# A change to a kernel

A Trainium2 kernel in raw Bass. Each change is traced through the code before it is run; then its result is given, and at the end why.

## The inputs

The reference program's inputs, by name, type and shape:

~~~text
L0_attn_x: float32 [8, 256, 128]
L0_attn_w_kv_down: float32 [128, 128]
L0_attn_w_kv_up: float32 [128, 2048]
L0_attn_w_q: float32 [128, 1024]
L0_attn_w_out: float32 [1024, 128]
L0_ffn_Wqkv: float32 [6, 128, 3072]
L0_ffn_q_scale: float32 [6, 64]
L0_ffn_k_scale: float32 [6, 64]
L0_ffn_Wo: float32 [6, 1024, 128]
L0_ffn_ln_g: float32 [6, 128]
L0_ffn_ln_b: float32 [6, 128]
L0_ffn_W1: float32 [6, 128, 682]
L0_ffn_b1: float32 [6, 682]
L0_ffn_W2: float32 [6, 341, 128]
L0_ffn_b2: float32 [6, 128]
~~~

## The kernel

This version passes the check below. Parts that the changes do not touch are left out, as marked.

~~~python
import itertools
from contextlib import ExitStack
import numpy as np
import concourse.bass as bass
from concourse import mybir
F32 = mybir.dt.float32
BF16 = mybir.dt.bfloat16
F32R = mybir.dt.float32r
ALU = mybir.AluOpType
ACT = mybir.ActivationFunctionType
AX_X = mybir.AxisListType.X
ds = bass.ds
P = 128
NB, T = 8, 256
TT = T // P
DEPTH = 6
H, D = 16, 64
G, HG = 4, 4
HD = H * D
GW = HG * D
STEPS = NB * G
WIN = 32
LN_EXP = "natural_log_exp_and_others"
INNER = P * 4 * 2 // 3
CW = [P, P, INNER - 2 * P]
PAIRS = NB // 2
# ... lines 27 to 34 left out
KEYS = 2 * WIN
TILES = P // WIN
UNITS = DEPTH * NB
# ... lines 38 to 44 stand in the diff
Q1, Q2, K1, K2, LG, LB, B2, BA, BG, NPAR = 0, 1, 2, 3, 4, 5, 6, 7, 10, 13
CONST = {}
_at = 0
for _name, _n in (("ident", P), ("mask_causal", 3 * P), ("mask_local", 4 * KEYS), ("blk", P),
# ... lines 49 to 52 left out
def constants():
    c = np.zeros((P, NCONST), np.float32)
    def put(name, a):
        at, n = CONST[name]
# ... lines 57 to 78 left out
    scale = base[:, None] ** ((pos[None, :] - T // 2) / (WIN // 2)).astype(np.float64)
# ... lines 80 to 83 left out
def build(nc, x, w_kv_down, w_kv_up, w_q, w_out, Wqkv, q_scale, k_scale, Wo, ln_g, ln_b, W1, b1, W2, b2, const, out):
    with ExitStack() as ctx:
        def sb(name, shape, dt=F32):
            return ctx.enter_context(nc.sbuf_tensor(name, shape, dt))
        def sem(name):
            return ctx.enter_context(nc.semaphore(name))
        consts = sb("consts", [P, NCONST])
        def con(name):
            at, n = CONST[name]
            return consts[:, at:at + n]
        ident = con("ident")
# ... lines 95 to 97 left out
        xs = sb("xs", [P, NB, T + 1])
        attn = sb("attn", [P, NB, T])
        xh = sb("xh", [P, NB, T])
# ... lines 101 to 107 left out
        wo = sb("wo", [P, HD // P, P])
        w1 = sb("w1", [P, 2 * INNER])
        w2 = sb("w2", [P, 3, P])
# ... lines 111 to 113 left out
        gain = sb("gain", [P, 2])
        gate_bias = sb("gate_bias", [P, 3])
        out_bias = sb("out_bias", [P, 4])
# ... lines 117 to 127 left out
        x_rows = zqk[:, 0:2, :, :, :].rearrange("p g a b t -> p (g a b t)").rearrange("p (n c) -> p n c", c=P)
        xn_rows = v_sb[:, 0, :, :].rearrange("p a t -> p (a t)").rearrange("p (n c) -> p n c", c=P)
# ... lines 130 to 132 left out
        spread = probs_t.rearrange("p h c -> p (h c)")[:, 0:HG * TILES * KEYS].rearrange("p (h s c) -> p h s c", h=HG, s=TILES)
# ... lines 134 to 137 left out
        yt = sb("yt", [P, HD // P, T])
        xc = sb("xc", [P, T])
        xc2 = sb("xc2", [P, T])
        ln_v = sb("ln_v", [P, T])
        rstd = sb("rstd", [P, T])
        gate = sb("gate", [P, 3, 2 * T])
        hid = sb("hid", [P, 3, 2 * T])
        tiny = sb("tiny", [P, 2])
# ... lines 146 to 149 left out
        pair_bank = ctx.enter_context(nc.psum_tensor("pair_bank", [P, 2, 512], F32))
        bank = [pair_bank[:, 0, :], pair_bank[:, 1, :]] + [ctx.enter_context(nc.psum_tensor(f"bank{i}", [P, 512], F32)) for i in range(2, 8)]
        B_T, B_M, B_X = bank[2], bank[3], bank[6]
        both = pair_bank[:, :, 0:4 * KEYS].rearrange("p a (k r) -> p a k r", r=KEYS)
        B_S, B_Q, B_K, B_Y, B_N = bank[:4], bank[4], bank[5], bank[6], bank[7]
        names = """const_in x_in small_in wkv_down_in wqk_in wv_in wo_in out_dma
# ... lines 156 to 162 stand in the diff
            scores_done top_ready shifted raised sum_ready part_ready weights_ready turned spread_ready lpv_done lyt_ready
            wo_in0 wo_in1 wo_in2 wo_in3 lwo_done lres_done xc_done xc_ready xc_squared var_done ln_var rstd_ready xh_raw xh_ready
            w1_gate_in w1_up_in w2_in gate_done gate_ready gelu_done up_done hid_ready mlp_done mlp_res""".split()
        S = {n: sem(n) for n in names}
        def after(eng, name, value):
            if not (isinstance(value, int) and value <= 0):
                eng.wait_ge(S[name], value)
# ... lines 170 to 181 left out
        def last_batch(step, ph, slot):
            for g in range(G):
                step(ph, NB - 1, ("s2", "post"), g, 1)
                slot(g - G)
# ... lines 186 to 192 stand in the diff
        def mlp_slot(s, first):
            return s % (2 * G) == first % (2 * G) and first <= s < first + 2 * G * MLPS
# ... lines 195 to 200 stand in the diff
            sp.dma_start(consts[:, :], const).then_inc(S["const_in"], 16)
            sp.dma_start(x_rows[:, :, :], x.rearrange("b (t p) c -> p (b t) c", p=P)).then_inc(S["x_in"], 16)
            sp.dma_start(wdown[:, :], w_kv_down).then_inc(S["wkv_down_in"], 16)
            sp.dma_start(wq, w_q).then_inc(S["wqk_in"], 16)
            sp.dma_start(wk, w_kv_up[:, 0:HD]).then_inc(S["wqk_in"], 16)
            sp.dma_start(wv, w_kv_up[:, HD:2 * HD]).then_inc(S["wv_in"], 16)
            sp.dma_start(wo[:, :, :], w_out.rearrange("(c p) n -> p c n", p=P)).then_inc(S["wo_in"], 16)
            def gate_weights(l):
                sp.dma_start(w1[:, INNER:2 * INNER], W1[ds(l, 1), :, INNER:2 * INNER].rearrange("a p n -> (a p) n")).then_inc(S["w1_gate_in"], 16)
# ... lines 210 to 246 left out
            def slot(s):
# ... lines 248 to 276 left out
                if l:
                    sp.wait_ge(S["gate_done"], 3 * PAIRS * l)
                    gate_weights(l)
                l = layer_begun(s, LAYER + 13)
                if l:
                    sp.wait_ge(S["up_done"], 3 * PAIRS * l)
                    up_weights(l)
                l = layer_begun(s, LAYER + 14)
# ... lines 285 to 291 stand in the diff
            for p in range(PAIRS):
                sp.wait_ge(S["rows_ready"], p + 1)
                b0 = 2 * p
                sp.dma_start(out[b0:b0 + 2, :, :].rearrange("b (t p) c -> p (b t) c", p=P),
                             xn_rows[:, TT * b0:TT * b0 + 2 * TT, :]).then_inc(S["out_dma"], 16)
            sp.wait_ge(S["out_dma"], 16 * PAIRS)
        @block.gpsimd
        def _(pool):
            pool.memset(tiny[:, 0:1], 2.0 ** -64).then_inc(S["tiny_ready"], 1)
# ... lines 301 to 307 left out
            def split_weights(src, g, high, count, done):
# ... lines 309 to 311 left out
                pool.tensor_tensor(w_low[:, :, cols], src[:, :, cols], w_high[:, :, cols].bitcast(F32), ALU.subtract).then_inc(S[done], 1)
# ... lines 313 to 315 left out
            def rotated(m, parity, idx, prod, mark):
                pool.wait_ge(S[prod], m + 1)
                after(pool, "zn_ready", m - 1)
                for half in range(2):
                    a = pool.tensor_tensor(z_raw[:, parity, idx, half, :], rot_u[:, idx, half, :], rot_v[:, idx, 1 - half, :], ALU.add)
# ... lines 321 to 326 stand in the diff
                    pool.wait_ge(S["bound_ready"], s + 4)
                    after(pool, f"z_in{(s + 1) % G}", 16 * 2 * HG * ((s + 1) // G + 1))
                    pool.wait_ge(S["k_summed"], s + 4)
                    normalise(s + 3, 1)
                if one:
                    pool.wait_ge(S["k_square"], s + 5)
                    pool.wait_ge(S["q_square"], s + 5)
                    after(pool, "n_done", s + 4)
                    pool.tensor_tensor(sqs[:, :, :], sq[:, :, 0, :], sq[:, :, 1, :], ALU.add).then_inc(S["sums_ready"], 1)
# ... lines 336 to 338 left out
                if one:
                    rotated(s + 4, s % 2, 0, "q_prod", "q_summed")
                for g in range(G):
                    l = layer_begun(s, LAYER - 7 + g)
                    if l:
# ... lines 344 to 352 stand in the diff
                pool.tensor_copy(x_high[:, 0, :], attn[:, i, :]).then_inc(S["cq_high"], 1)
                pool.wait_ge(S["cq_high"], i + 1)
                pool.tensor_tensor(x_low[:, 0, :], attn[:, i, :], x_high[:, 0, :].bitcast(F32), ALU.subtract).then_inc(S["cq_split"], 1)
                pool.wait_ge(S["latent_ready"], i // 2 + 1)
                after(pool, "v_done", G * i)
                pool.tensor_copy(x_high[:, 1, :], xh[:, i, :]).then_inc(S["ck_high"], 1)
                pool.wait_ge(S["ck_high"], i + 1)
                pool.tensor_tensor(x_low[:, 1, :], xh[:, i, :], x_high[:, 1, :].bitcast(F32), ALU.subtract).then_inc(S["ck_split"], 1)
# ... lines 361 to 366 left out
            for i in range(1, NB):
                split_causal(i)
            pool.wait_ge(S["w_in"], 16 * 3)
# ... lines 370 to 376 stand in the diff
            act.preload_act_table_set(LN_EXP)
            flat = xn_rows[:, :, :].rearrange("p a c -> p (a c)")
            act.wait_ge(S["centred"], 1)
            act.activation(xh[:, :, :].rearrange("p a c -> p (a c)"), flat, ACT.Square).then_inc(S["squared"], 1)
            act.wait_ge(S["tiny_ready"], 2)
            act.wait_ge(S["var_sum"], 1)
            act.activation(stats[:, 2, :], stats[:, 1, :], ACT.Ln, bias=tiny[:, 1:2], scale=1.0 / P).then_inc(S["rstd_ln"], 1)
            act.wait_ge(S["rstd_ln"], 1)
            act.activation(stats[:, 3, :], stats[:, 2, :], ACT.Exp, scale=-0.5).then_inc(S["rstd_row"], 1)
# ... lines 386 to 389 left out
            def exps(n, pair):
                for h in (2 * pair, 2 * pair + 1):
                    act.wait_ge(S["nm_ready"], HG * n + h + 1)
                    at = 0
                    for t, (k0, w) in enumerate(SPANS):
                        a = act.activation(probs[:, h, t * P + k0:t * P + k0 + w], B_S[h][:, at:at + w], ACT.Exp,
                                           bias=nm[:, h, t:t + 1], accum_out=rsum[:, h, t:t + 1])
# ... lines 397 to 411 left out
            def causal(ph, b, has, g, odd):
# ... lines 413 to 427 left out
                if late:
                    j, og = i if g else i - 1, (g - 1) % G
# ... lines 430 to 445 left out
            def rotary_scales(l):
                act.activation(par_rot[:, 0:LG], pars[:, 0:LG, ds(l, 1)].rearrange("p n a -> p (n a)"), ACT.Copy)
                act.activation(par_rot[:, LG:LG + 2], pars[:, Q2:LG:2, ds(l, 1)].rearrange("p n a -> p (n a)"), ACT.Copy, scale=-1.0).then_inc(S["rot_par_ready"], 1)
            def rotary_tables(l, idx):
                act.wait_ge(S["rot_par_ready"], l + 1)
                for part, c2 in enumerate((2 * idx + 1, LG + idx)):
                    j = 2 * idx + part
                    for half, c in enumerate((2 * idx, c2)):
                        m = act.activation(tabs[:, j, half, :], con("rot")[:, j * T:(j + 1) * T], ACT.Copy, scale=par_rot[:, c:c + 1])
                m.then_inc(S[("q_tabs_ready", "k_tabs_ready")[idx]], 1)
            def squares(m, done, src, idx, mark):
# ... lines 457 to 462 stand in the diff
                three, four = active(s, 0, GROUPS), active(s, 1, GROUPS + 1)
                normed = g == 0 and active(s, 2 * G, 2 * G + GROUPS)
                if two and s >= 0:
                    values_out(s + 3)
# ... lines 467 to 488 stand in the diff
                if two:
                    m = s + 3
                    act.wait_ge(S["n_done"], m + 1)
                    act.activation(ln_n(m), B_N[:, :].rearrange("p (a t) -> p a t", a=2), ACT.Ln, bias=tiny[:, 0:1], scale=LNS).then_inc(S["ln_done"], 1)
                    act.wait_ge(S["ln_done"], m + 1)
                    after(act, "zn_ready", m)
                    act.activation(rinv(m), ln_n(m), ACT.Exp, scale=-0.5).then_inc(S["rinv_ready"], 1)
# ... lines 496 to 501 left out
                l = layer_begun(s, LAYER - 4)
                if l:
# ... lines 504 to 522 stand in the diff
                        act.wait_ge(S["gate_done"], 3 * p + c + 1)
                        after(act, "hid_ready", 3 * p + c - 2)
# ... lines 525 to 538 stand in the diff
                l = layer_begun(s, LAYER + 10)
                if l:
                    gate_biases(l)
# ... lines 542 to 546 left out
            rotary_tables(0, 1)
            rotary_tables(0, 0)
            middle(act, causal, 0)
# ... lines 550 to 555 stand in the diff
            pe.wait_ge(S["const_in"], 16)
            pe.wait_ge(S["masks_ready"], 3)
            pe.wait_ge(S["xn_ready"], 1)
            for p in range(PAIRS):
# ... lines 560 to 599 left out
            def weigh_values(n, g, pair, odd):
# ... lines 601 to 603 left out
                for h in (2 * pair, 2 * pair + 1):
                    pt_taken(n, h)
                    f = slice(g * GW + h * D, g * GW + (h + 1) * D)
                    rows, at = slice(D * (h % 2), D * (h % 2) + D), T * pair
                    pe.matmul(B_Y[rows, at:at + T], v_sb[:, odd, 0, f], probs_t[:, h, P:3 * P], start=True, stop=True,
                              tile_position=(0, D * (h % 2)), skip_group_check=True)
                    mm = pe.matmul(B_Y[rows, at + P:at + T], v_sb[:, odd, 1, f], probs_t[:, h, 0:P], start=False, stop=True,
# ... lines 611 to 613 left out
            def project_causal(j, bankx, g, src, mark):
                for half in range(2):
                    cols, dst = slice(g * GW + half * P, g * GW + half * P + P), bankx[:, half * T:(half + 1) * T]
                    pe.matmul(dst, w_high[:, j, cols], x_high[:, src, :], start=True, stop=False)
                    pe.matmul(dst, w_low[:, j, cols], x_high[:, src, :], start=False, stop=False)
                    mm = pe.matmul(dst, w_high[:, j, cols], x_low[:, src, :], start=False, stop=True)
                mm.then_inc(S[mark], 1)
            def causal(ph, b, has, g, odd):
                i = b
                s1, s2, post = ("s1" in has), ("s2" in has), ("post" in has)
                last = s2 and not s1
# ... lines 625 to 630 left out
                if post and s2 and g:
                    after(pe, "zq_ready", n1 if s1 else i * G + G)
                if post and s2 and g == 1:
# ... lines 634 to 642 stand in the diff
                    if not s2:
                        pe.wait_ge(S["c_split_done"], g + 1)
                    after(pe, "zk_ready", n1)
# ... lines 646 to 656 left out
                if s1:
# ... lines 658 to 665 left out
                    for t in range(TT):
                        dst, tokens = B_N[:, t * GW:(t + 1) * GW], slice(t * P, (t + 1) * P)
                        pe.matmul(dst, x_high[:, 1, tokens], w_high[:, 2, cols], start=True, stop=False)
                        pe.matmul(dst, x_high[:, 1, tokens], w_low[:, 2, cols], start=False, stop=False)
                        mm = pe.matmul(dst, x_low[:, 1, tokens], w_high[:, 2, cols], start=False, stop=True)
                    mm.then_inc(S["v_done"], 1)
                if last:
                    queries(g)
                if s2:
# ... lines 675 to 680 stand in the diff
                m.then_inc(S["wo_done"], 1)
            def keys(m):
                g, unit = m % G, m // G
                if m == 0:
                    pe.wait_ge(S["zk_ready"], STEPS)
                if g == 0:
                    pe.wait_ge(S["x_split"], unit + 1)
                if m % LAYER < G:
                    pe.wait_ge(S["split_done"], G * (m // LAYER) + g + 1)
                project(m, 1, B_K, g, unit % 2, "lk_done", ("k_prod", "k_square"))
# ... lines 691 to 701 stand in the diff
                pe.wait_ge(S[f"z_in{g}"], 16 * 2 * HG * (unit + 1))
                after(pe, "weights_ready", n)
                for a in range(2):
                    pe.matmul(bank[a][:, 0:4 * KEYS], ident_b[:, :], mask_b["local"][:, :], start=True, stop=True)
                for pair in range(2):
                    for x in range(2):
                        for tile in range(TILES):
                            j = block_of(tile, x)
                            k0, skip = max(WIN * (j - 1), 0), WIN if j == 0 else 0
                            at = (2 * pair + x) * KEYS
                            for a in range(2):
                                rows = slice(D * a, D * a + D)
                                mm = pe.matmul(bank[a][WIN * tile:WIN * tile + WIN, at + skip:at + KEYS], zqk[rows, g, 0, pair, WIN * j:WIN * j + WIN],
# ... lines 715 to 717 left out
            def turn_windows(n):
                pe.wait_ge(S["weights_ready"], n + 1)
                after(pe, "lyt_ready", n)
                for h in range(HG):
                    m = pe.transpose(B_T[:, h * P:(h + 1) * P], scored[:, h % 2, 2 * (h // 2):2 * (h // 2) + 2, :].rearrange("p x r -> p (x r)"), ident)
                m.then_inc(S["turned"], 1)
            def weigh_windows(n, unit, g, odd):
                pe.wait_ge(S["lv_ready"], n + 1)
                pe.wait_ge(S[f"v_late_in{g}"], 32 * (unit + 1))
                pe.wait_ge(S["spread_ready"], n + 1)
                for pair, tile, a in itertools.product(range(2), range(TILES), range(2)):
                    h, t = 2 * pair + a, tile // 2
                    f = slice(g * GW + h * D, g * GW + (h + 1) * D)
                    y = B_T[D * a:D * a + D, T * pair:T * pair + T].rearrange("p (t x s c) -> p t s x c", t=TT, x=2, s=2)
                    mm = pe.matmul(y[:, t, tile % 2, :, :], (v_sb if tile % 2 else v_late)[:, odd, t, f], spread[:, h, tile, :], start=True, stop=True,
                                   tile_position=(0, D * a), skip_group_check=True)
                mm.then_inc(S["lpv_done"], 1)
            def project(m, j, bankx, g, odd, mark, taken):
                for name in taken:
                    after(pe, name, m)
                for half in range(2):
# ... lines 739 to 741 left out
                    mm = pe.matmul(dst, w_high[:, j, cols], x_low[:, odd, :], start=False, stop=True)
                mm.then_inc(S[mark], 1)
            def values(m, g, odd):
# ... lines 745 to 748 left out
                for t in range(TT):
                    dst, tokens = B_N[:, t * GW:(t + 1) * GW], slice(t * P, (t + 1) * P)
                    pe.matmul(dst, x_high[:, odd, tokens], w_high[:, 2, cols], start=True, stop=False)
                    pe.matmul(dst, x_high[:, odd, tokens], w_low[:, 2, cols], start=False, stop=False)
                    mm = pe.matmul(dst, x_low[:, odd, tokens], w_high[:, 2, cols], start=False, stop=True)
                mm.then_inc(S["lv_done"], 1)
            def slot(s):
# ... lines 756 to 758 left out
                if s == 1:
                    pe.wait_ge(S["spread_zero"], 2)
# ... lines 761 to 764 left out
                if one:
                    keys(s + 4)
                if s == 0:
# ... lines 768 to 784 stand in the diff
                    weigh_windows(s - 1, (s - 1) // G, (s - 1) % G, (s - 1) // G % 2)
                for c in range(3):
                    if mlp_slot(s, 13 + c):
                        p = (s - 13 - c) // (2 * G)
                        b = 2 * p % NB
                        if c == 0:
                            pe.wait_ge(S["xh_ready"], 2 * p + 2)
                            after(pe, "mlp_res", p)
                            if p % PAIRS == 0:
                                pe.wait_ge(S["w1_gate_in"], 16 * (p // PAIRS + 1))
# ... lines 795 to 798 left out
                        at = INNER + c * P
# ... lines 800 to 814 left out
                if mlp_slot(s, 20):
# ... lines 816 to 820 left out
                    for c in range(3):
                        mm = pe.matmul(B_M[:, :], w2[0:CW[c], c, :], hid[0:CW[c], c, :], start=(c == 0), stop=(c == 2))
# ... lines 823 to 836 left out
                if g == 3 and active(s, 7, 7 + GROUPS):
# ... lines 838 to 843 left out
                    pe.matmul(B_M[:, 0:T], con("avg"), xc2[:, :], start=True, stop=True).then_inc(S["var_done"], 1)
            first_batch(causal, 0)
            middle(pe, causal, 0)
            for g in range(G):
                causal(0, NB - 1, ("s2", "post"), g, 1)
            turn(causal, 0, ("post",))
# ... lines 850 to 860 stand in the diff
            dve.tensor_copy(ident_b[:, :], ident).then_inc(S["masks_ready"], 1)
            dve.tensor_copy(mask_b["causal"][:, :], con("mask_causal")).then_inc(S["masks_ready"], 1)
            dve.tensor_copy(mask_b["local"][:, :], con("mask_local")).then_inc(S["masks_ready"], 1)
            NT = NB * TT
            dve.wait_ge(S["x_in"], 16)
            dve.tensor_reduce(stats[:, 0, :], x_rows[:, :, :], AX_X, ALU.add).then_inc(S["mean"], 1)
            dve.wait_ge(S["mean"], 1)
            dve.tensor_scalar(stats[:, 1, :], stats[:, 0, :], 1.0 / P, None, ALU.mult).then_inc(S["mean"], 1)
# ... lines 869 to 875 left out
            for p in range(PAIRS):
                dve.wait_ge(S["xnt_done"], p + 1)
                src = bank[p][:, :].rearrange("p (a t) -> p a t", a=2)
# ... lines 879 to 883 left out
            def maxima(n, pair):
                for h in (2 * pair, 2 * pair + 1):
                    dve.wait_ge(S["qk_done"], HG * n + h + 1)
                    at = 0
# ... lines 888 to 907 left out
            def causal(ph, b, has, g, odd):
                i = b
                s1, s2, post = ("s1" in has), ("s2" in has), ("post" in has)
                n, n1 = i * G + g, (i + 1) * G + g
                if s2:
                    maxima(n, 0)
                if late_pair(g, has):
# ... lines 915 to 921 stand in the diff
                    pt_out(n, 0)
                if s1:
# ... lines 924 to 943 left out
            def rotate(m, idx, src, done, taken, mark):
                dve.wait_ge(S[done], m + 1)
                after(dve, taken, m)
                if m % LAYER == 0:
                    dve.wait_ge(S[("q_tabs_ready", "k_tabs_ready")[idx]], m // LAYER + 1)
                src = src[:, :].rearrange("p (a t) -> p a t", a=2)
                dve.tensor_tensor(rot_u[:, idx, :, :], src, tabs[:, 2 * idx, :, :], ALU.mult)
                dve.tensor_tensor(rot_v[:, idx, :, :], src, tabs[:, 2 * idx + 1, :, :], ALU.mult).then_inc(S[mark], 1)
            def split_input(unit, b, odd):
                src = xs[:, b, 0:T]
# ... lines 954 to 959 stand in the diff
            def slot(s):
# ... lines 961 to 986 stand in the diff
                    dve.wait_ge(S["rinv_ready"], s + 4)
                    dve.tensor_scalar(rinv(s + 3), rinv(s + 3), 1e12 / ROOT, None, ALU.min).then_inc(S["bound_ready"], 1)
                if s == 0:
# ... lines 990 to 1001 stand in the diff
                    after(dve, "mlp_res", (s + 8 - LAYER) // (2 * G) + 1)
                    split_input(unit, (s + 8) // G % NB, (s + 8) // G % 2)
# ... lines 1004 to 1014 stand in the diff
                if l:
                    out_biases(l)
            dve.wait_ge(S["latent_ready"], PAIRS)
# ... lines 1018 to 1020 left out
            middle(dve, causal, 0)
            dve.wait_ge(S["v_done"], STEPS)
            split_input(0, 0, 0)
# ... lines 1024 to 1039 stand in the diff
def kernel(**inputs):
    import concourse.bacc as bacc
    from concourse.bass_utils import run_bass_kernel_spmd
# ... lines 1043 to 1056 left out
~~~

## The check

Each version is built for the chip and then run in the instruction-level simulator with its race detector on. The run must end, and the outputs must be finite and agree with the reference within bounds. A version can fail by a data race, a semaphore race, a deadlock, NaN or inf, wrong values, a read of memory that it has not written, or a refusal by the build. The simulator fills memory that was never written with NaN and refuses most reads of bytes that still belong to an earlier tile.

## Change 1, to the kernel above

~~~diff
--- before.py
+++ after.py
@@ -38,7 +38,7 @@
 GROUPS = UNITS * G
 LAYER = NB * G
 MLPS = UNITS // 2
-FIRST, LAST = -4, GROUPS + 14
+FIRST = -4
 def block_of(slot, x):
     return 4 * (slot // 2) + slot % 2 + 2 * x
 PT_ON_DVE, PT_ON_ACT = (1, 3), (0, 2)
@@ -156,7 +156,7 @@
             tiny_ready zeros_ready masks_ready mean centred squared var_sum rstd_ln rstd_row xn_ready xnt_done xt_ready xs_ready
             pars_turned pars_ready c_split_high c_split_done cq_high cq_split ck_high ck_split down_done latent_ready
             q_done k_done zq_ready zk_ready v_done v_ready qk_done nm_ready exp_done rrec_ready pn_ready pt_done pt_dve pt_act pv_done
-            yt_ready wo_done res_done fin_sum fin_done rows_ready""".split()
+            yt_ready wo_done res_done fin_sum fin_done rows_ready rest_sum""".split()
         names += """spread_zero w_in split_high split_done rot_par_ready q_tabs_ready k_tabs_ready gain_ready gate_bias_ready out_bias_ready
             x_high_ready x_split lk_done lq_done lv_done k_prod q_prod k_square q_square sums_ready k_summed q_summed
             n_done ln_done rinv_ready bound_ready zn_ready z_in0 z_in1 z_in2 z_in3 lv_ready v_late_in0 v_late_in1 v_late_in2 v_late_in3
@@ -186,7 +186,7 @@
         def turn(step, ph, has):
             step(ph, NB, has, 0, 0)
         def stream(slot):
-            for s in range(LAST):
+            for s in range(GROUPS):
                 slot(s)
         def active(s, first, last):
             return first <= s < last
@@ -195,6 +195,8 @@
         def layer_begun(s, at):
             l, k = divmod(s - at, LAYER)
             return l + 1 if k == 0 and 0 <= l < DEPTH - 1 else 0
+        W, N, L = UNITS - 1, GROUPS - 1, MLPS - 1
+        UP_BANKS, GATE_BANKS, ROW_BANKS = (0, 1, 4), (3, 2, 5), (5, 7, 7, 0)
         block = ctx.enter_context(nc.Block())
         @block.sync
         def _(sp):
@@ -285,7 +287,7 @@
                 if l:
                     sp.wait_ge(S["mlp_done"], PAIRS * l)
                     down_weights(l)
-            for s in range(FIRST, LAST):
+            for s in range(FIRST, GROUPS):
                 slot(s)
             sp.wait_ge(S["scores_done"], GROUPS)
             sp.dma_start(x_rows[:, :, :], x.rearrange("b (t p) c -> p (b t) c", p=P)).then_inc(S["x_in"], 16)
@@ -321,6 +323,9 @@
                 a.then_inc(S[mark], 1)
             def slot(s):
                 one, two = active(s, -4, GROUPS - 4), active(s, -3, GROUPS - 3)
+                if s == 0:
+                    pool.wait_ge(S["pv_done"], STEPS)
+                    pool.memset(spread[:, :, :, :], 0.0).then_inc(S["spread_zero"], 1)
                 if one:
                     rotated(s + 4, s % 2, 1, "k_prod", "k_summed")
                 if two:
@@ -344,9 +349,6 @@
                         pool.wait_ge(S["w_in"], 16 * 3 * (l + 1))
                         pool.wait_ge(S["lv_done"], s + 4)
                         split_weights(w_qkv, g, "split_high", G * l + g + 1, "split_done")
-                if s == 0:
-                    pool.wait_ge(S["pv_done"], STEPS)
-                    pool.memset(spread[:, :, :, :], 0.0).then_inc(S["spread_zero"], 1)
             def split_causal(i):
                 pool.wait_ge(S["xt_ready"], i // 2 + 1)
                 after(pool, "q_done", G * i)
@@ -370,7 +372,7 @@
             for g in range(G):
                 pool.wait_ge(S["v_done"], STEPS - G + g + 1)
                 split_weights(w_qkv, g, "split_high", g + 1, "split_done")
-            for s in range(FIRST, LAST):
+            for s in range(FIRST, GROUPS):
                 slot(s)
         @block.scalar
         def _(act):
@@ -457,6 +459,38 @@
                 act.wait_ge(S[done], m + 1)
                 after(act, "sums_ready", m)
                 act.activation(sq[:, idx, :, :], src[:, :].rearrange("p (a t) -> p a t", a=2), ACT.Square).then_inc(S[mark], 1)
+            def spread_out(n):
+                act.wait_ge(S["turned"], n + 1)
+                after(act, "lpv_done", n)
+                tiles = B_T.rearrange("p (h s c) -> p h s c", h=HG, s=TILES)
+                for x in range(2):
+                    rows = slice(KEYS * x, KEYS * x + KEYS)
+                    a = act.activation(spread[rows, :, :, WIN * x:WIN * x + WIN], tiles[rows, :, :, :], ACT.Copy)
+                a.then_inc(S["spread_ready"], 1)
+            def deviations(w, src):
+                act.wait_ge(S["var_done"], w + 1)
+                act.activation(ln_v[:, :], src[:, 0:T], ACT.Ln, bias=tiny[:, 1:2]).then_inc(S["ln_var"], 1)
+                act.wait_ge(S["ln_var"], w + 1)
+                after(act, "xh_raw", w)
+                act.activation(rstd[:, :], ln_v[:, :], ACT.Exp, scale=-0.5).then_inc(S["rstd_ready"], 1)
+            def gained(w):
+                act.wait_ge(S["xh_raw"], w + 1)
+                act.activation(xh[:, w % NB, :], xc[:, :], ACT.Identity, bias=gain[:, 1:2], scale=gain[:, 0:1]).then_inc(S["xh_ready"], 1)
+            def xc_squares(w):
+                act.wait_ge(S["xc_ready"], w + 1)
+                after(act, "var_done", w)
+                act.activation(xc2[:, :], xc[:, :], ACT.Square).then_inc(S["xc_squared"], 1)
+            def output_out(n):
+                og = n % G
+                act.wait_ge(S["lpv_done"], n + 1)
+                after(act, "lwo_done", n + 1 - G)
+                act.activation(yt[:, 2 * og:2 * og + 2, :], B_T.rearrange("p (c t) -> p c t", c=2), ACT.Copy).then_inc(S["lyt_ready"], 1)
+            def gelus(p):
+                act.preload_act_table(ACT.Gelu)
+                act.wait_ge(S["gate_ready"], 3 * p + 3)
+                act.activation(gate[:, 0:2, :], gate[:, 0:2, :], ACT.Gelu).then_inc(S["gelu_done"], 1)
+            def last_gelus(p):
+                act.activation(gate[0:CW[2], 2, :], gate[0:CW[2], 2, :], ACT.Gelu).then_inc(S["gelu_done"], 1)
             def slot(s):
                 g = s % G
                 one, two = active(s, -4, GROUPS - 4), active(s, -3, GROUPS - 3)
@@ -467,22 +501,11 @@
                 if s == 1:
                     act.wait_ge(S["spread_zero"], 2)
                 if four:
-                    act.wait_ge(S["turned"], s)
-                    after(act, "lpv_done", s - 1)
-                    tiles = B_T.rearrange("p (h s c) -> p h s c", h=HG, s=TILES)
-                    for x in range(2):
-                        rows = slice(KEYS * x, KEYS * x + KEYS)
-                        a = act.activation(spread[rows, :, :, WIN * x:WIN * x + WIN], tiles[rows, :, :, :], ACT.Copy)
-                    a.then_inc(S["spread_ready"], 1)
+                    spread_out(s - 1)
                 if mlp_slot(s, 17):
                     act.preload_act_table_set(LN_EXP)
                 if normed:
-                    w = (s - 8) // G
-                    act.wait_ge(S["var_done"], w + 1)
-                    act.activation(ln_v[:, :], B_M[:, 0:T], ACT.Ln, bias=tiny[:, 1:2]).then_inc(S["ln_var"], 1)
-                    act.wait_ge(S["ln_var"], w + 1)
-                    after(act, "xh_raw", w)
-                    act.activation(rstd[:, :], ln_v[:, :], ACT.Exp, scale=-0.5).then_inc(S["rstd_ready"], 1)
+                    deviations((s - 8) // G, B_M)
                 if three:
                     act.wait_ge(S["shifted"], s + 1)
                     act.activation(both, both, ACT.Exp).then_inc(S["raised"], 1)
@@ -504,19 +527,11 @@
                     act.wait_ge(S["q_prod"], LAYER * l)
                     rotary_tables(l, 0)
                 if g == 3 and active(s, 7, 7 + GROUPS):
-                    w = (s - 7) // G
-                    act.wait_ge(S["xc_ready"], w + 1)
-                    after(act, "var_done", w)
-                    act.activation(xc2[:, :], xc[:, :], ACT.Square).then_inc(S["xc_squared"], 1)
+                    xc_squares((s - 7) // G)
                 if normed:
-                    w, b = (s - 8) // G, (s - 8) // G % NB
-                    act.wait_ge(S["xh_raw"], w + 1)
-                    act.activation(xh[:, b, :], xc[:, :], ACT.Identity, bias=gain[:, 1:2], scale=gain[:, 0:1]).then_inc(S["xh_ready"], 1)
+                    gained((s - 8) // G)
                 if four:
-                    og = (s - 1) % G
-                    act.wait_ge(S["lpv_done"], s)
-                    after(act, "lwo_done", s - G)
-                    act.activation(yt[:, 2 * og:2 * og + 2, :], B_T.rearrange("p (c t) -> p c t", c=2), ACT.Copy).then_inc(S["lyt_ready"], 1)
+                    output_out(s - 1)
                 for c in range(3):
                     if mlp_slot(s, 13 + c):
                         p = (s - 13 - c) // (2 * G)
@@ -525,14 +540,11 @@
                         act.activation(gate[0:CW[c], c, :], B_M[0:CW[c], :], ACT.Identity, bias=gate_bias[0:CW[c], c:c + 1]).then_inc(S["gate_ready"], 1)
                 session = mlp_slot(s, 16)
                 if session:
-                    p = (s - 16) // (2 * G)
-                    act.preload_act_table(ACT.Gelu)
-                    act.wait_ge(S["gate_ready"], 3 * p + 3)
-                    act.activation(gate[:, 0:2, :], gate[:, 0:2, :], ACT.Gelu).then_inc(S["gelu_done"], 1)
+                    gelus((s - 16) // (2 * G))
                 if one:
                     squares(s + 4, "lq_done", B_Q, 0, "q_square")
                 if session:
-                    act.activation(gate[0:CW[2], 2, :], gate[0:CW[2], 2, :], ACT.Gelu).then_inc(S["gelu_done"], 1)
+                    last_gelus((s - 16) // (2 * G))
                 l = layer_begun(s, LAYER + 6)
                 if l:
                     gains(l)
@@ -550,6 +562,21 @@
             last_batch(causal, 0, slot)
             turn(causal, 0, ("post",))
             stream(slot)
+            spread_out(N)
+            deviations(W - 1, B_M)
+            output_out(N)
+            gained(W - 1)
+            gelus(L - 1)
+            last_gelus(L - 1)
+            act.preload_act_table_set(LN_EXP)
+            xc_squares(W)
+            deviations(W, bank[2])
+            gained(W)
+            act.preload_act_table(ACT.Gelu)
+            for c in range(3):
+                act.wait_ge(S["gate_done"], 3 * L + c + 1)
+                act.wait_ge(S["hid_ready"], 3 * L - 3 + c + 1)
+                act.activation(gate[0:CW[c], c, :], bank[GATE_BANKS[c]][0:CW[c], :], ACT.Gelu, bias=gate_bias[0:CW[c], c:c + 1]).then_inc(S["gelu_done"], 1)
         @block.tensor
         def _(pe):
             pe.sem_inc(S["wo_done"], 1)
@@ -634,9 +661,8 @@
                     pe.wait_ge(S["wo_in"], 16)
                     pe.wait_ge(S["yt_ready"], G * i)
                     if last:
-                        pe.wait_ge(S["q_square"], 1)
-                        pe.wait_ge(S["q_prod"], 1)
-                    project_out(B_Q)
+                        pe.wait_ge(S["lv_ready"], 1)
+                    project_out(B_N if last else B_Q)
                 if s1:
                     if g == 0:
                         pe.wait_ge(S["ck_split"], i + 2)
@@ -675,6 +701,18 @@
                     weigh_values(n, g, 0, odd)
                 if last:
                     values(g, g, 0)
+            def project_group(n):
+                og, unit = n % G, n // G
+                pe.wait_ge(S["lyt_ready"], n + 1)
+                if n % LAYER < G:
+                    pe.wait_ge(S[f"wo_in{og}"], 16 * (n // LAYER + 1))
+                if og == 0:
+                    after(pe, "lres_done", unit)
+                if n == 0:
+                    pe.wait_ge(S["res_done"], NB)
+                for c in (2 * og, 2 * og + 1):
+                    mm = pe.matmul(B_X[:, 0:T], wo[:, c, :], yt[:, c, :], start=(c == 0), stop=(c == HD // P - 1))
+                mm.then_inc(S["lwo_done"], 1)
             def project_out(bankx):
                 for c in range(HD // P):
                     m = pe.matmul(bankx[:, 0:T], wo[:, c, :], yt[:, c, :], start=(c == 0), stop=(c == HD // P - 1))
@@ -691,11 +729,11 @@
             def queries(m):
                 if m == 0:
                     pe.wait_ge(S["zq_ready"], STEPS)
-                if m == 1:
-                    pe.wait_ge(S["res_done"], NB - 1)
                 project(m, 0, B_Q, m % G, m // G % 2, "lq_done", ("q_prod", "q_square"))
             def norms(m):
                 pe.wait_ge(S["lv_ready"], m + 1)
+                if m == 0:
+                    pe.wait_ge(S["res_done"], NB - 1)
                 pe.wait_ge(S["sums_ready"], m + 1)
                 pe.matmul(B_N[:, :], con("blk"), sqs[:, :, :].rearrange("p a t -> p (a t)"), start=True, stop=True).then_inc(S["n_done"], 1)
             def windows(n, unit, g):
@@ -768,17 +806,7 @@
                     pe.wait_ge(S["yt_ready"], STEPS)
                     project_out(B_Y)
                 if active(s, 2, GROUPS + 2):
-                    n, og, unit = s - 2, (s - 2) % G, (s - 2) // G
-                    pe.wait_ge(S["lyt_ready"], n + 1)
-                    if (s - 2) % LAYER < G:
-                        pe.wait_ge(S[f"wo_in{og}"], 16 * ((s - 2) // LAYER + 1))
-                    if og == 0:
-                        after(pe, "lres_done", unit)
-                    if n == 0:
-                        pe.wait_ge(S["res_done"], NB)
-                    for c in (2 * og, 2 * og + 1):
-                        mm = pe.matmul(B_X[:, 0:T], wo[:, c, :], yt[:, c, :], start=(c == 0), stop=(c == HD // P - 1))
-                    mm.then_inc(S["lwo_done"], 1)
+                    project_group(s - 2)
                 if two:
                     norms(s + 3)
                 if four:
@@ -850,11 +878,52 @@
             for h in range(HG):
                 pt_taken(STEPS - 1, h)
             stream(slot)
-            for p in range(PAIRS):
+            def rows(p):
                 pe.wait_ge(S["fin_sum"], p + 1)
                 for k in range(2 * TT):
-                    m = pe.transpose(bank[p][:, k * P:(k + 1) * P], xh[:, 2 * p + k // 2, (k % 2) * P:(k % 2 + 1) * P], ident)
+                    m = pe.transpose(bank[ROW_BANKS[p]][:, k * P:(k + 1) * P], xh[:, 2 * p + k // 2, (k % 2) * P:(k % 2 + 1) * P], ident)
                 m.then_inc(S["fin_done"], 1)
+            def hidden(p, c, at, bankx, mark):
+                b = 2 * p % NB
+                pe.matmul(bankx[0:CW[c], :], w1[:, at + c * P:at + c * P + CW[c]], xh[:, b:b + 2, :].rearrange("p a t -> p (a t)"),
+                          start=True, stop=True).then_inc(S[mark], 1)
+            turn_windows(N)
+            project_group(N - 1)
+            weigh_windows(N, W, G - 1, W % 2)
+            pe.wait_ge(S["q_prod"], GROUPS)
+            pe.wait_ge(S["q_square"], GROUPS)
+            for c in range(3):
+                hidden(L - 1, c, 0, bank[UP_BANKS[c]], "up_done")
+            pe.wait_ge(S["k_prod"], GROUPS)
+            pe.wait_ge(S["k_square"], GROUPS)
+            rows(0)
+            project_group(N)
+            pe.wait_ge(S["lres_done"], UNITS)
+            pe.wait_ge(S["ln_var"], W)
+            pe.matmul(bank[3][:, 0:T], con("center"), xs[:, NB - 1, 0:T], start=True, stop=True).then_inc(S["xc_done"], 1)
+            pe.wait_ge(S["xc_squared"], UNITS)
+            pe.matmul(bank[2][:, 0:T], con("avg"), xc2[:, :], start=True, stop=True).then_inc(S["var_done"], 1)
+            for c in range(3):
+                pe.wait_ge(S["hid_ready"], 3 * L - 3 + c + 1)
+                mm = pe.matmul(bank[6][:, :], w2[0:CW[c], c, :], hid[0:CW[c], c, :], start=(c == 0), stop=(c == 2))
+            mm.then_inc(S["mlp_done"], 1)
+            pe.wait_ge(S["ln_done"], GROUPS)
+            rows(1)
+            pe.wait_ge(S["xh_ready"], UNITS)
+            pe.wait_ge(S["ln_var"], UNITS)
+            pe.wait_ge(S["rows_ready"], 1)
+            for c in range(3):
+                hidden(L, c, INNER, bank[GATE_BANKS[c]], "gate_done")
+            for c in range(3):
+                hidden(L, c, 0, bank[UP_BANKS[c]], "up_done")
+            pe.wait_ge(S["rows_ready"], 2)
+            rows(2)
+            pe.wait_ge(S["mlp_res"], L)
+            for c in range(3):
+                pe.wait_ge(S["hid_ready"], 3 * L + c + 1)
+                mm = pe.matmul(bank[6][:, :], w2[0:CW[c], c, :], hid[0:CW[c], c, :], start=(c == 0), stop=(c == 2))
+            mm.then_inc(S["mlp_done"], 1)
+            rows(3)
         @block.vector
         def _(dve):
             dve.wait_ge(S["const_in"], 16)
@@ -915,7 +984,7 @@
                     pt_out(n - 1, 1)
                 if post and s2 and g == 1:
                     dve.wait_ge(S["wo_done"], i + 1)
-                    dve.tensor_copy(attn[:, ds(b - 1, 1), :].rearrange("p a t -> p (a t)"), B_Q[:, 0:T]).then_inc(S["res_done"], 1)
+                    dve.tensor_copy(attn[:, ds(b - 1, 1), :].rearrange("p a t -> p (a t)"), (B_Q if s1 else B_N)[:, 0:T]).then_inc(S["res_done"], 1)
                 if s2:
                     probabilities(n, 0)
                     maxima(n, 1)
@@ -954,6 +1023,42 @@
                 dve.tensor_copy(x_high[:, odd, :], src).then_inc(S["x_high_ready"], 1)
                 dve.wait_ge(S["x_high_ready"], unit + 1)
                 dve.tensor_tensor(x_low[:, odd, :], src, x_high[:, odd, :].bitcast(F32), ALU.subtract).then_inc(S["x_split"], 1)
+            def mlp_residual(p, bankx):
+                b = 2 * p % NB
+                dve.wait_ge(S["mlp_done"], p + 1)
+                for rows, at in ((slice(0, 64), 0), (slice(64, P), 1)):
+                    dst = xs[rows, b:b + 2, at:at + T]
+                    a = dve.scalar_tensor_tensor(out=dst, in0=bankx[rows, :].rearrange("p (a t) -> p a t", a=2), scalar=out_bias[rows, 0:1], in1=dst, op0=ALU.add, op1=ALU.add)
+                a.then_inc(S["mlp_res"], 1)
+            def centred_out(w):
+                dve.wait_ge(S["xc_done"], w + 1)
+                after(dve, "xh_ready", w)
+                dve.tensor_copy(xc[:, :], B_M[:, 0:T]).then_inc(S["xc_ready"], 1)
+            def normed_out(w):
+                dve.wait_ge(S["rstd_ready"], w + 1)
+                dve.tensor_tensor(xc[:, :], xc[:, :], rstd[:, :], ALU.mult).then_inc(S["xh_raw"], 1)
+            def residual(w):
+                b = w % NB
+                dve.wait_ge(S["lwo_done"], G * (w + 1))
+                for rows, at in ((slice(0, 64), 0), (slice(64, P), 1)):
+                    dst = xs[rows, b, at:at + T]
+                    a = dve.tensor_tensor(dst, B_X[rows, 0:T], dst, ALU.add)
+                a.then_inc(S["lres_done"], 1)
+            def hidden_out(p, c, bankx, gelus):
+                dve.wait_ge(S["up_done"], 3 * p + c + 1)
+                dve.wait_ge(S["gelu_done"], gelus)
+                after(dve, "mlp_done", p)
+                dve.scalar_tensor_tensor(out=hid[0:CW[c], c, :], in0=bankx[0:CW[c], :], scalar=out_bias[0:CW[c], 1 + c:2 + c],
+                                         in1=gate[0:CW[c], c, :], op0=ALU.add, op1=ALU.mult).then_inc(S["hid_ready"], 1)
+            def whole(p):
+                dve.wait_ge(S["mlp_res"], MLPS - PAIRS + p + 1)
+                for rows, at in ((slice(0, 64), 0), (slice(64, P), 1)):
+                    a = dve.tensor_tensor(xh[rows, 2 * p:2 * p + 2, :], xs[rows, 2 * p:2 * p + 2, at:at + T], attn[rows, 2 * p:2 * p + 2, :], ALU.add)
+                a.then_inc(S["fin_sum"], 1)
+            def rows_out(p):
+                dve.wait_ge(S["fin_done"], p + 1)
+                tiles = slice(2 * TT * p, 2 * TT * (p + 1))
+                dve.tensor_tensor(xn_rows[:, tiles, :], bank[ROW_BANKS[p]][:, :].rearrange("p (k c) -> p k c", c=P), x_rows[:, tiles, :], ALU.add).then_inc(S["rows_ready"], 1)
             def out_biases(l):
                 dve.tensor_copy(out_bias[:, :], pars[:, B2:B2 + 4, ds(l, 1)].rearrange("p n a -> p (n a)")).then_inc(S["out_bias_ready"], 1)
                 dve.wait_ge(S["out_bias_ready"], l + 1)
@@ -961,26 +1066,15 @@
                 g = s % G
                 one, two, three = active(s, -4, GROUPS - 4), active(s, -3, GROUPS - 3), active(s, 0, GROUPS)
                 if mlp_slot(s, 21):
-                    p = (s - 21) // (2 * G)
-                    b = 2 * p % NB
-                    dve.wait_ge(S["mlp_done"], p + 1)
-                    for rows, at in ((slice(0, 64), 0), (slice(64, P), 1)):
-                        dst = xs[rows, b:b + 2, at:at + T]
-                        a = dve.scalar_tensor_tensor(out=dst, in0=B_M[rows, :].rearrange("p (a t) -> p a t", a=2), scalar=out_bias[rows, 0:1], in1=dst, op0=ALU.add, op1=ALU.add)
-                    a.then_inc(S["mlp_res"], 1)
+                    mlp_residual((s - 21) // (2 * G), B_M)
                 if g == 3 and active(s, 7, 7 + GROUPS):
-                    w = (s - 7) // G
-                    dve.wait_ge(S["xc_done"], w + 1)
-                    after(dve, "xh_ready", w)
-                    dve.tensor_copy(xc[:, :], B_M[:, 0:T]).then_inc(S["xc_ready"], 1)
+                    centred_out((s - 7) // G)
                 if three:
                     shift_windows(s)
                 if one:
                     rotate(s + 4, 1, B_K, "lk_done", "k_summed", "k_prod")
                 if g == 0 and active(s, 8, 8 + GROUPS):
-                    w = (s - 8) // G
-                    dve.wait_ge(S["rstd_ready"], w + 1)
-                    dve.tensor_tensor(xc[:, :], xc[:, :], rstd[:, :], ALU.mult).then_inc(S["xh_raw"], 1)
+                    normed_out((s - 8) // G)
                 if three:
                     weigh_down(s)
                 if two:
@@ -990,12 +1084,7 @@
                     dve.wait_ge(S["wo_done"], NB + 1)
                     dve.tensor_copy(attn[:, NB - 1, :], B_Y[:, 0:T]).then_inc(S["res_done"], 1)
                 if g == 1 and active(s, 5, 5 + GROUPS):
-                    w, b = (s - 5) // G, (s - 5) // G % NB
-                    dve.wait_ge(S["lwo_done"], G * (w + 1))
-                    for rows, at in ((slice(0, 64), 0), (slice(64, P), 1)):
-                        dst = xs[rows, b, at:at + T]
-                        a = dve.tensor_tensor(dst, B_X[rows, 0:T], dst, ALU.add)
-                    a.then_inc(S["lres_done"], 1)
+                    residual((s - 5) // G)
                 if g == 0 and active(s, -4, GROUPS - 8):
                     unit = (s + 8) // G
                     after(dve, "lv_done", G * (unit - 1))
@@ -1004,11 +1093,7 @@
                 for c in range(3):
                     if mlp_slot(s, 17 + c):
                         p = (s - 17 - c) // (2 * G)
-                        dve.wait_ge(S["up_done"], 3 * p + c + 1)
-                        dve.wait_ge(S["gelu_done"], 2 * p + (2 if c == 2 else 1))
-                        after(dve, "mlp_done", p)
-                        dve.scalar_tensor_tensor(out=hid[0:CW[c], c, :], in0=B_M[0:CW[c], :], scalar=out_bias[0:CW[c], 1 + c:2 + c],
-                                                 in1=gate[0:CW[c], c, :], op0=ALU.add, op1=ALU.mult).then_inc(S["hid_ready"], 1)
+                        hidden_out(p, c, B_M, 2 * p + (2 if c == 2 else 1))
                 if one:
                     rotate(s + 4, 0, B_Q, "q_square", "q_summed", "q_prod")
                 l = layer_begun(s, LAYER + 15)
@@ -1024,16 +1109,33 @@
             last_batch(causal, 0, slot)
             turn(causal, 0, ("post",))
             stream(slot)
-            dve.wait_ge(S["mlp_res"], MLPS)
+            whole(0)
+            whole(1)
+            normed_out(W - 1)
+            residual(W)
+            centred_out(W)
+            for c in range(3):
+                hidden_out(L - 1, c, bank[UP_BANKS[c]], 2 * L - 2 + (2 if c == 2 else 1))
             dve.wait_ge(S["x_in"], 32)
-            for p in range(PAIRS):
-                for rows, at in ((slice(0, 64), 0), (slice(64, P), 1)):
-                    a = dve.tensor_tensor(xh[rows, 2 * p:2 * p + 2, :], xs[rows, 2 * p:2 * p + 2, at:at + T], attn[rows, 2 * p:2 * p + 2, :], ALU.add)
-                a.then_inc(S["fin_sum"], 1)
-            for p in range(PAIRS):
-                dve.wait_ge(S["fin_done"], p + 1)
-                tiles = slice(2 * TT * p, 2 * TT * (p + 1))
-                dve.tensor_tensor(xn_rows[:, tiles, :], bank[p][:, :].rearrange("p (k c) -> p k c", c=P), x_rows[:, tiles, :], ALU.add).then_inc(S["rows_ready"], 1)
+            rows_out(0)
+            normed_out(W)
+            mlp_residual(L - 1, bank[6])
+            last = slice(NB - 2, NB)
+            dve.wait_ge(S["lres_done"], UNITS)
+            for rows, at in ((slice(0, 64), 0), (slice(64, P), 1)):
+                a = dve.tensor_tensor(attn[rows, last, :], xs[rows, last, at:at + T], attn[rows, last, :], ALU.add)
+            a.then_inc(S["rest_sum"], 1)
+            rows_out(1)
+            hidden_out(L, 0, bank[UP_BANKS[0]], 2 * L + 1)
+            whole(2)
+            for c in (1, 2):
+                hidden_out(L, c, bank[UP_BANKS[c]], 2 * L + c + 1)
+            rows_out(2)
+            dve.wait_ge(S["mlp_done"], MLPS)
+            dve.wait_ge(S["rest_sum"], 1)
+            dve.scalar_tensor_tensor(out=xh[:, last, :], in0=bank[6][:, :].rearrange("p (a t) -> p a t", a=2), scalar=out_bias[:, 0:1],
+                                     in1=attn[:, last, :], op0=ALU.add, op1=ALU.add).then_inc(S["fin_sum"], 1)
+            rows_out(3)
 _INS = ["L0_attn_x", "L0_attn_w_kv_down", "L0_attn_w_kv_up", "L0_attn_w_q", "L0_attn_w_out", "L0_ffn_Wqkv",
         "L0_ffn_q_scale", "L0_ffn_k_scale", "L0_ffn_Wo", "L0_ffn_ln_g", "L0_ffn_ln_b", "L0_ffn_W1", "L0_ffn_b1",
         "L0_ffn_W2", "L0_ffn_b2"]
~~~

### Trace

1. The hunks in order.
 - `LAST` goes and `rest_sum` is added. `stream`, SP and Pool loops end at `GROUPS`.
 - New names are W=47, N=191, L=23, `UP_BANKS` (0,1,4), `GATE_BANKS` (3,2,5), `ROW_BANKS` (5,7,7,0).
 - Pool's `spread` memset moves to the head of slot 0.
 - ACT: inline blocks become functions, and a hand-written tail follows.
 - PE: the last causal `project_out` moves from bank 4 to bank 7. The `q_square`/`q_prod` waits become `lv_ready`. The `res_done` wait moves from `queries(1)` to `norms(0)`. `project_group` is factored out, and a tail is added.
 - DVE: the copy source follows the bank move, blocks become functions, and a tail is added.

2. Which work falls outside s ≤ 191? UNITS=48, GROUPS=192, MLPS=24.
 - Windows: the loop turns and weighs up to n=190 and projects up to n=189. The tail has turn and weigh of 191 and project of 190 and 191.
 - Residual (s=5+4w): s=189 is w=46, so 47 is in the tail.
 - Centring (s=7+4w): s=191 is w=46, so 47 is in the tail. Normalising (s=8+4w): s=188 is w=45, so 46 and 47 are in the tail.
 - MLP: gates at 13+c+8p reach p=22 at 189, 190, 191. GELU at 192 for p=22 is in the tail. The hid slots 17+c reach p=21 by s=187, the down product at 188 is p=21, and its residual at 189 is p=21.
 - The tail covers p=22 and p=23. `layer_begun` stops at l=5, for example at s=174 for offset LAYER+14, so no weight load is lost. The set is complete on the printed lines.

3. Pool memset at slot 0. It waits `pv_done` ≥ 32. Could it starve something needed for the 32nd increment? PE, ACT and DVE all finish `turn` before `stream`, and the last causal weighing precedes slot 0. Pool slot 0's products serve m=3 and 4, needed in the stream. No cycle appears. `wait_ge(S["spread_zero"], 2)` still protects readers; its other increment is left out and unaltered.

4. `project_out(B_N if last else B_Q)`, at batch 7, g=1. Bank 7 holds `values(0)`, read by ACT before `lv_ready` 1, which PE now awaits. DVE copies from `(B_Q if s1 else B_N)`, and `last` is `s2 and not s1`, so the sides agree. Can bank 7 be overwritten before the copy? Its next writer in the values/norms alternation is `norms(0)`, which waits `res_done` ≥ 7. Batch 6's result makes the count exactly 7. If `norms(0)` were issued before this projection, that wait would hang. Its early call and that of `values_out(0)` lie in left-out lines, so their placement is not proved. `values(1)` needs bank 7 after `norms(0)`, so it inherits the wait.

5. Bank 4 after this: `queries(0)` waits `zq_ready` STEPS, and the previous B_Q projection was copied during batch 6. Dropping the wait at `queries(1)` leaves no unread result in bank 4.

6. PE tail, first half.
 - `turn_windows(191)` waits `weights_ready` 192 and `lyt_ready` 191, both from slot 191. `weigh_windows` waits `spread_ready` 192 before reusing bank 2.
 - `hidden(22,c,0)` writes banks 0, 1, 4. Windows 191 is finished by `weights_ready` 192, and bank 4 by `q_prod` and `q_square` 192. xh batches 4 and 5 were covered by the gate's `xh_ready` 46.
 - `rows(0)` uses bank 5 after `k_prod` and `k_square` 192. `fin_sum` 1 comes from `whole(0)`, which needs `mlp_res` 21, reached by p=20 in the loop.
 - `project_group(191)` waits `lyt_ready` 192. That comes from ACT `output_out(191)`, placed before the GELUs.

7. Does centring w=47 collide? PE waits `lres_done` 48 and `ln_var` 47 before bank 3. ACT's p=22 gate reads of bank 3 precede that Ln in ACT's FIFO. `avg` goes to bank 2 after `lyt_ready` 192, whose activation is the last reader. `centred_out(47)` waits `xh_ready` 47, so xc is no longer read. `deviations(47)` waits `xh_raw` 47 before rewriting rstd.

8. Cross-engine order for w=47. DVE runs normed 46, residual 47, centred 47, then three `hidden_out(22)`. ACT runs deviations 46, output 191, gained 46, GELU 22, then squares 47. The hidden waits are `gelu_done` 45, 45, 46, given before ACT waits `xc_ready` 48. PE's `xc_squared` 48 follows. DVE's `rows_out(0)` needs `fin_done` 1, already issued earlier on PE, and `x_in` 32, which SP issues after `scores_done` 192. No circular wait.

9. Down product p=22: `hid_ready` 67 to 69 into bank 6, emptied by `lres_done` 48. `mlp_done` is 23. DVE's `mlp_residual(22, bank[6])` gives `mlp_res` 23. `rows(1)` in bank 7 waits `ln_done` 192, the last reader of `norms(191)`. `fin_sum` 2 came from `whole(1)` with `mlp_res` 22, from slot 189.

10. Last MLP. PE waits `xh_ready` 48, `ln_var` 48, `rows_ready` 1. Bank 3 is free through centred_out, then `xh_ready`; bank 2 through `ln_var` 48; bank 5 through `rows_out(0)`. Up banks 0, 1, 4 are free since hid_ready 69. ACT waits `gate_done` 70 to 72 and `hid_ready` 67 to 69 before overwriting gate. One `Gelu` with the bias replaces Identity then Gelu, the same function. `gelu_done` was 2·23=46, and the waits are 47, then 48 and 49, matching `2*L + c + 1`.

11. DVE order: `hidden_out(23,0)` precedes `whole(2)`, and PE issues all ups before `rows(2)`, so `up_done` 70 is available. `whole(2)` needs `mlp_res` 23 and rewrites xh 4:6, whose readers ended before `mlp_done` 23. `rows(2)` reuses bank 7 after `rows_ready` 2. Final product: bank 6 after `mlp_res` 23, `hid_ready` up to 72.

12. Final sum. `attn[6:8]` takes xs with the half-shift undone, after `lres_done` 48. `rest_sum` 1 orders the same-engine read, which matters because the Trainium skill's page "VectorE: DVE Perf Modes" says DRAIN does not make a read-after-write safe. Then bank 6 plus bias plus attn goes to xh 6:8, with one PSUM tensor input and matching [128,2,256] shapes. Every reader of xh 6:8 ended by `mlp_done` 24. `rows(3)` in bank 0 follows `hid_ready` 70.

13. Is `xn_rows` safe? It overlays `v_sb[:,0]`. Unit 47 uses parity 1. Unit 46's `v_late_in` counts were awaited by PE before `rows(0)`, and DVE writes after `fin_done` 1.

14. ACT tables: `LN_EXP` is preloaded before Ln and Exp of w=47, and Gelu again afterwards. PE and ACT on banks 2, 3, 5 never overlap by the waits in step 10; "PSUM — Partial Sum Buffer" makes such an overlap an error even at disjoint columns.

15. Weighing: no fault was found. The riskiest new access is the bank-7 projection at batch 7. It is closed by `lv_ready` 1 before and by `res_done` 7 in `norms(0)` after, with a residual hang risk from unseen call placement. The forecast is a pass.

Verdict before the run: it passes the check (chance of passing: 84 in 100).

### Result

The version passed the check. It also gave the right result on a Trainium2 chip.

## Why change 1 passed

A near version failed with a data race:

~~~text
RaceCondition: Single-core race (core 0)
READ(xs) without proper synchronization with prior op WRITE(xs) which is DVE instruction #3034, but this READ is only synchronized with DVE instructions through #3033.
Prior Instruction I-37618 : DVE TensorScalarPtr wait:S[mlp_done]>=23 out=[dt.float32@xs_set+1028:[[2056, 64], [257, 2], [1, 256]]] in=[dt.float32@bank6_set:[[512, 64], [1, 512]], dt.float32@out_bias_set:[[4, 64], [1, 1]], dt.float32@xs_set+1028:[[2056, 64], [257, 2], [1, 256]]] op0=AluOpType.add reverse0=False op1=AluOpType.add reverse1=False apply_transpose=False is_tensor_scalar_addr=False is_scalar_tensor_tensor=True is_tensor_tensor_scan=False negate_second_output=False 
[cut]
~~~

From that version to this one:

~~~diff
--- before.py
+++ after.py
@@ -1052,4 +1052,5 @@
                                          in1=gate[0:CW[c], c, :], op0=ALU.add, op1=ALU.mult).then_inc(S["hid_ready"], 1)
             def whole(p):
+                dve.wait_ge(S["mlp_res"], MLPS - PAIRS + p + 1)
                 for rows, at in ((slice(0, 64), 0), (slice(64, P), 1)):
                     a = dve.tensor_tensor(xh[rows, 2 * p:2 * p + 2, :], xs[rows, 2 * p:2 * p + 2, at:at + T], attn[rows, 2 * p:2 * p + 2, :], ALU.add)
@@ -1121,4 +1122,5 @@
             mlp_residual(L - 1, bank[6])
             last = slice(NB - 2, NB)
+            dve.wait_ge(S["lres_done"], UNITS)
             for rows, at in ((slice(0, 64), 0), (slice(64, P), 1)):
                 a = dve.tensor_tensor(attn[rows, last, :], xs[rows, last, at:at + T], attn[rows, last, :], ALU.add)
~~~

The easiest place to break is the DVE tail, where `whole` now runs while residual writes are recent. Earlier, one `dve.wait_ge(S["mlp_res"], MLPS)` stood before every final sum. The change removes it and puts `whole(2)` after `mlp_residual(L - 1, bank[6])`, which writes batches 4 and 5 of `xs`. The wait inside `whole`, 24 - 4 + 2 + 1 = 23 for p=2, orders that read.

The near version lacked it. Its message names the write waiting `mlp_done` 23, `out_bias` as scalar, offset 1028 = 4·257 in `xs_set`: the first half of that residual. The reader is not named. It is likely the first half of `whole(2)`, because the other added wait guards batches 6 and 7. "Only through #3033" fits: `hidden_out(L, 0, ...)` waits `gelu_done` 47, which reaches back through `xh_ready` 48 to `normed_out(W)`, issued just before the residual.

The rule is in the Trainium skill's "VectorE: DVE Perf Modes": the DRAIN does not make a same-engine read-after-write safe. The message enforces the same. `wait_ge(S["lres_done"], UNITS)` states the order after `residual(W)` directly, though the `mlp_done` 23 wait in `mlp_residual(L - 1, bank[6])` already reaches it, because PE waits `lres_done` 48 before that product. That line removed alone, and the near version on a chip, are not run.

The trace in hindsight. The forecast was right. Step 11 decided it with "`whole(2)` needs `mlp_res` 23", and step 12 with the waits on `lres_done` 48 and `rest_sum` 1. Those are same-engine orders, and the message shows the `mlp_res` one to be needed, though step 15 ranked bank 7 as the riskier place. Recounted: gates of p=22 at slots 189 to 191, `gelu_done` waits 47, 48, 49, `mlp_res` waits 21, 22, 23. Step 4 rested on left-out lines for the early calls of `norms(0)` and `values_out(0)`, and its order of `values(1)` after `norms(0)` is a guess. The pass settles the hang doubt there.

To carry over. When a loop's tail is unrolled and one wait before all final sums is split up, check each DVE read of bytes that an earlier DVE instruction wrote for a semaphore wait reaching that very write, since queue order and DRAIN do not supply it.
